# A change to a kernel

A Trainium2 kernel in raw Bass. Each change is traced through the code before it is run; then its result is given, and at the end why.

## The inputs

The reference program's inputs, by name, type and shape:

~~~text
x: float32 [32, 128, 128]
cond_512: float32 [32, 64]
itok_BxS_0_999: int32 [32, 128]
itok_BxS_0_4: int32 [32, 128]
cond_64: float32 [32, 64]
fside_Bx32_0: float32 [32, 32]
mask_BxS_ik0: int32 [32, 128]
L0_cond_k_aff_w: float32 [128, 64]
L0_cond_k_aff_b: float32 [128]
L0_cond_k_w: float32 [128, 128]
L0_cond_k_b: float32 [128]
L0_cond_o_aff_w: float32 [128, 64]
L0_cond_o_aff_b: float32 [128]
L0_cond_o_w: float32 [128, 128]
L0_cond_o_b: float32 [128]
L0_ffn_sim_matrix: float32 [128, 16]
L0_ffn_gates: float32 [16]
L0_ffn_q_proj: float32 [16, 128, 128]
L0_ffn_k_proj: float32 [16, 128, 128]
L0_ffn_v_proj: float32 [16, 128, 128]
L0_ffn_o_proj: float32 [16, 128, 128]
L1_cond_pw_g: float32 [125, 128]
L1_cond_pw_b: float32 [125, 128]
L1_cond_cp_g: float32 [5, 128]
L1_cond_cp_b: float32 [5, 128]
L1_cond_tm_g: float32 [5, 128]
L1_cond_tm_b: float32 [5, 128]
L1_cond_ms_g: float32 [3, 128]
L1_cond_ms_b: float32 [3, 128]
L1_cond_mem_W1: float32 [64, 128]
L1_cond_mem_b1: float32 [128]
L1_cond_mem_W2: float32 [128, 128]
L1_cond_mem_b2: float32 [128]
L1_cond_mem_g: float32 [128]
L1_cond_mem_be: float32 [128]
L1_cond_noi_W1: float32 [64, 128]
L1_cond_noi_b1: float32 [128]
L1_cond_noi_W2: float32 [128, 128]
L1_cond_noi_b2: float32 [128]
L1_cond_noi_g: float32 [128]
L1_cond_noi_be: float32 [128]
L1_cond_res_W1: float32 [32, 128]
L1_cond_res_b1: float32 [128]
L1_cond_res_W2: float32 [128, 128]
L1_cond_res_b2: float32 [128]
L1_cond_res_g: float32 [128]
L1_cond_res_be: float32 [128]
L1_cond_int_W1: float32 [768, 128]
L1_cond_int_b1: float32 [128]
L1_cond_int_W2: float32 [128, 128]
L1_cond_int_b2: float32 [128]
L1_cond_int_g: float32 [128]
L1_cond_int_be: float32 [128]
L1_cond_aw: float32 [6]
L1_ffn_router_w: float32 [8, 128]
L1_ffn_w_gate: float32 [8, 256, 128]
L1_ffn_w_up: float32 [8, 256, 128]
L1_ffn_w_down: float32 [8, 128, 256]
~~~

## The kernel

This version passes the check below. Parts that the changes do not touch are left out, as marked.

~~~python
from contextlib import ExitStack
from itertools import chain
import concourse.bass as bass
from concourse import mybir
F32 = mybir.dt.float32
F32R = mybir.dt.float32r
I32 = mybir.dt.int32
U32 = mybir.dt.uint32
ALU = mybir.AluOpType
ACT = mybir.ActivationFunctionType
AX = mybir.AxisListType.X
P = 128
NBATCH = 32
NTOK = NBATCH * P
TILES = 4
BLK = TILES * P
NBLK = NTOK // BLK
HEADS = 16
HD = P // HEADS
E0 = 16
E1 = 8
HID = 256
GROUP = NBLK // 2
EXPERT_ROWS = GROUP * BLK
MTILES = 2 * GROUP * BLK // P + E1 - 1
SORTED_ROWS = E1 * EXPERT_ROWS + (E1 - 1) * P
# ... lines 27 to 33 stand in the diff
RSQRT_SEED = 0x5F3759DF
NZ0 = NBLK * E0
SECOND_BANK = 5
class Signal:
    def __init__(self, sem, *names):
        self.sem, self.names, self.n = sem, names, 0
        self.place = {name: k for k, name in enumerate(names)}
    def at(self, b, name):
        return self.sem, b * len(self.names) + self.place[name] + 1
    def up(self, b, name):
        self.n += 1
        assert self.at(b, name)[1] == self.n, (name, b, self.n)
        return self.sem, 1
class Once:
    def __init__(self, engine):
        self.engine, self.reached = engine, {}
    def wait_ge(self, sem, value):
        if value > self.reached.get(id(sem), 0):
            self.engine.wait_ge(sem, value)
            self.reached[id(sem)] = value
def view(ap, offset, dims):
    return bass.AP(ap.tensor, ap.offset + offset, [list(ap.ap[0])] + dims)
def bc(ap, n):
    return ap.unsqueeze(2).broadcast_to([P, TILES, n])
def across(ap, n):
    return ap.unsqueeze(1).broadcast_to([P, TILES, n])
def weave(main, *others):
    for _ in main:
        for stage, n in others:
            for _ in range(n):
                next(stage, None)
def finish(*stages):
    while stages:
        stages = [stage for stage in stages if next(stage, False)]
def step(stage, n):
    for _ in range(n):
        next(stage, None)
def col(j):
    return slice(j * P, (j + 1) * P)
def tiles_of(ap):
    return ap.rearrange("p (t f) -> p t f", t=TILES)
def numbered(*stems):
    out = []
    for s in stems:
        out += [s] if isinstance(s, str) else [f"{s[0]}{k}" for k in range(s[1])]
    return out
NORM = ["bn0", "bn1", "bn2", "bn3", "ag0", "ag1", "ag2", "ag3", "eps", "seed",
        "a0", "b0", "y0", "a1", "b1", "y1", "a2", "b2", "y2", "shift"]
OUT_STEPS = [step for j in range(TILES) for step in (f"half{j}", f"whole{j}")]
TERM_STEPS = [step for j in range(TILES) for step in [f"x{j}"] + [f"e{E0 * j + n}" for n in range(E0)]]
XS, KEYS, TURNED, MIRROR, TOP, EXP, VALS, TOTAL, O_TURNED, OUTS, SQUARE, LOGITS = (
    -39, -36, -35, -28, -27, -26, -24, -20, -16, -15, -14, -13)
UNIT, BEST, MASK, GATE_EXP, WEIGH, W_HI, SPLIT, WT = -12, -11, -10, -9, -8, -7, -6, -5
PROD = (-34, -32, -31, -30)
SUM = (-33, -31, -30, -29)
QT, SCORES, SOFT, PT, W_OUT, VT, PV, V_SPLIT, PROJ_OUT = 16, 17, 18, 19, 20, 20, 21, 22, 23
WSPLIT = -38
STATS1, Z1, PN, F1, F2, STATS2, TAB, Z2, F0, TAB0, MIX, H2, STATS3, Z3, YT, ROWS, COPIES, ROUTER, CHOOSE, RANK, PLACE, SORT = (
# ... lines 92 to 100 stand in the diff
def build_program(nc, ins, out):
    with ExitStack() as ctx:
        build(nc, ins, out, ctx)
def build(nc, ins, out, ctx):
    def semaphore(name):
        return ctx.enter_context(nc.semaphore(name))
    def signal(name, *steps):
# ... lines 108 to 114 stand in the diff
        words = 1
        for n in shape[1:]:
            words *= n
        first = at_word.get((where, layer), 0)
        at_word[where, layer] = first + -(-words // 8) * 8
        assert at_word[where, layer] <= end_word[where], (where, name)
        byte = region[where] + 4 * first
        return nc.alloc_sbuf_tensor_at(f"{name}_l{layer}", shape, dt, offset=byte)[:], byte
    def at(where, layer, name, shape, dt=F32):
        return placed(where, layer, name, shape, dt)[0]
    def several(n, where, layer, name, shape, dt=F32):
        return [at(where, layer, f"{name}{k}", shape, dt) for k in range(n)]
    bank = [ctx.enter_context(nc.psum_tensor(f"bank{k}", [P, 512], F32))[:] for k in range(8)]
    banks4 = [tiles_of(b) for b in bank]
    const = whole("const", [P, 272])
    ident, ones, iota = const[:, 0:128], const[:, 128:256], const[:, 256:272]
    sel_raw = whole("sel_raw", [LO + E0, E0])
    x1 = whole("x1", [P, NBATCH, P])
    p0 = whole("p0", [P, 298])
    aw = whole("aw", [P, 6])
    p1 = whole("p1", [P, 1833])
# ... lines 136 to 141 stand in the diff
    H, J, O, R = "heads", "projections", "outputs", "rings"
    z = several(3, R, 0, "z", [P, BLK])
# ... lines 144 to 152 stand in the diff
    x0T.append(last_x0T)
    lg = tiles_of(bank[7][:, 0:128])[:, :, 0:E0 + 1]
    logs, ways, mask, gross = (tiles_of(bank[7][:, 128 + 64 * k:192 + 64 * k]) for k in range(4))
    w_bank = ways
    picked = tiles_of(bank[7][:, 384:416]).bitcast(U32)
    sq_p, y_p, a_p, top_p, sum_p, *pick_p = (bank[7][:, 416 + TILES * k:416 + TILES * (k + 1)] for k in range(7))
    sq_s, y_s, b_s, none, gate, inv = several(6, J, 0, "rv", [P, TILES])
    best = at(J, 0, "best", [P, TILES, 8])
    second_way, put, less, grown = several(4, J, 0, "gate", [P, TILES, E0])
    whl = several(2, J, 0, "whl", [P, TILES, LO + E0])
    sn = at(J, 0, "sn", [P, E0])
    sig_gates = at(J, 0, "sig_gates", [P, 2, E0])
    xT = several(2, H, 0, "xT", [P, BLK])
    xsT = at(H, 0, "xsT", [P, BLK])
    kT = at(H, 0, "kT", [P, BLK])
    osT = kT
    kk = at(H, 0, "kk", [P, TILES, P + P // 2])
    kd = several(2, H, 0, "kd", [P, TILES, HD, 2 * HEADS])
    prod = at(H, 0, "prod", [P, HEADS, 9, HD])
    dbl = at(H, 0, "dbl", [P, TILES, 2 * HEADS, 7])
    sc = several(2, H, 0, "sc", [P, TILES, HEADS, HEADS])
    mx = at(H, 0, "mx", [P, TILES, HEADS])
    den = several(2, H, 0, "den", [P, TILES, HEADS])
    osum = at(H, 0, "osum", [P, TILES, P])
    av, av_byte = [], []
    for k in range(4):
        ap, byte = placed(H, 0, f"av{k}", [P, QH * HD * HEADS])
        av.append(ap)
        av_byte.append(byte)
    def scratch(name, shape, byte):
        return nc.alloc_sbuf_tensor_at(name, shape, F32, offset=byte)[:]
    sq_w = scratch("sq_w", [P, 2, P], av_byte[0])
    sq_style = scratch("sq_style", [P, 2, NBATCH], av_byte[0] + 1024)
    sq_sim = scratch("sq_sim", [P, E0], av_byte[0] + 1280)
    nrm_tmp = scratch("nrm_tmp", [P, 3, 80], av_byte[1])
    aw_tmp = scratch("aw_tmp", [P, 4, 6], av_byte[1] + 960)
    p64 = scratch("p64", [64, 288], av_byte[2])
    wo = [at(O, 0, f"wo{h}", [P, E0, P], F32R) for h in ("hi", "lo")]
    pT = at(O, 0, "pT", [P, BLK])
    x0sq = pT
    w_tok = several(3, O, 0, "w_tok", [P, TILES, E0])
    qT = several(3, O, 0, "qT", [P, BLK])
# ... lines 195 to 197 left out
    oh = several(2, O, 0, "oh", [P, BLK], F32R)
    ol = several(2, O, 0, "ol", [P, BLK], F32R)
    sm = at(O, 0, "sm", [P, 4, TILES])
    w_out = several(2, O, 0, "w_out", [P, TILES, E0])
# ... lines 202 to 229 left out
    assert at_word[H, 1] <= 3 * BLK
# ... lines 231 to 234 left out
    s1T, s1T_byte = placed(H, 1, "s1T", [P, BLK])
    tabs = [at(H, 1, "tabs_hl", [LO + 8, 4, P], F32R),
            nc.alloc_sbuf_tensor_at("tabs_tmp", [LO + 8, 4, P], F32R, offset=s1T_byte)[:]]
    ids, ids_byte = zip(*(placed(H, 1, f"ids{k}", [LO + 8, BLK], I32) for k in range(2)))
    onehot = [nc.alloc_sbuf_tensor_at(f"onehot{k}", [LO + 8, BLK], F32R, offset=ids_byte[k])[:] for k in range(2)]
    pw = at(H, 1, "pw", [P, TILES, 2 * P])
    stats = several(2, H, 1, "stats", [P, TILES, 6])
    mean_var = several(2, H, 1, "mean_var", [P, TILES, 2])
    rstd = several(2, H, 1, "rstd", [P, 4, TILES])
    z1 = at(H, 1, "xn", [P, TILES, P])
    z2 = at(H, 1, "pn", [P, TILES, P])
    fT = several(3, H, 1, "fT", [P, BLK])
    gT = [fT[0], fT[1], at(H, 1, "gT", [P, BLK])]
    h2 = at(H, 1, "h2", [P, TILES, P])
    yT = at(H, 1, "yT", [P, BLK])
    yx = [at(H, 1, "yx0", [P, TILES, 2, ROW]), nc.alloc_sbuf_tensor_at(
        "yx1", [P, TILES, 2, ROW], F32, offset=x0T_last_byte)[:]]
    rl = at(H, 1, "rl", [P, TILES, E1])
    top1 = at(H, 1, "top1", [P, TILES, 8])
    topi1 = at(H, 1, "topi1", [P, TILES, 8], U32)
    r1 = at(H, 1, "r1", [P, 2, TILES])
    pick = at(H, 1, "pick", [P, 2, TILES])
    chosen = at(H, 1, "chosen", [P, 2, TILES, E1])
    marks = at(H, 1, "marks", [P, TILES + 1, E1], F32R)
    upper_r, ones_r = several(2, H, 1, "tri", [P, P], F32R)
    before = at(H, 1, "before", [P, TILES, E1])
    places = at(H, 1, "places", [P, 2, TILES, E1])
    pos_f = at(H, 1, "pos_f", [P, 2, TILES])
    pos = several(2, H, 1, "pos", [P, 2, TILES], U32)
    filled = at(H, 1, "filled", [P, E1])
    n_tiles = at(H, 1, "n_tiles", [1, E1], I32)
    tile_sum = at(H, 1, "tile_sum", [1, E1 + 1, E1])
    tile_first = at(H, 1, "tile_first", [1, E1 + 1])
    reached = at(H, 1, "reached", [1, MTILES, E1 + 1])
    tile_ix = at(H, 1, "tile_ix", [1, 3, MTILES])
    tile_row = several(2, H, 1, "tile_row", [1, MTILES], I32)
    tile_expert = several(2, H, 1, "tile_expert", [1, MTILES], I32)
    xs = several(XS_RING, R, 1, "xs", [P, ROW])
    xh = several(2, R, 1, "xh", [P, P], F32R)
    xl = several(2, R, 1, "xl", [P, P], F32R)
    sg = several(2, R, 1, "sg", [P, HID])
    hp = several(2, R, 1, "hp", [P, HID])
    hh = several(2, R, 1, "hh", [P, HID], F32R)
    hl = several(2, R, 1, "hl", [P, HID], F32R)
    res = several(RES_RING, R, 1, "res", [P, P])
    dest = at(R, 1, "dest", [P, 2 * MTILES], U32)
# ... lines 281 to 287 stand in the diff
    xT_loaded = [semaphore(f"xT_loaded{k}") for k in range(2)]
# ... lines 289 to 297 stand in the diff
    res_written = [semaphore(f"res_written{k}") for k in range(RES_RING)]
    parts_loaded = [semaphore(f"parts_loaded{k}") for k in range(GROUP)]
    out_written = semaphore("out_written")
    setup_pe = signal("setup_pe", "style", "norm")
    setup_dve = signal("setup_dve", *numbered("style", "squares", "added", "seed", ("n", 9), "sn",
                                              "sig", "awmax", "awless", "awinv", "aw", "sel"))
    setup_act = signal("setup_act", "tanh", "awexp")
    zeroed = signal("zeroed", "whl0", "whl1", "row")
    weight_hi = signal("weight_hi", "w")
    weight_lo, weight_lo_dve = signal("weight_lo", "w"), signal("weight_lo_dve", "w")
    in_act = signal("in_act", *numbered(("x", 4)))
    keys_act = signal("keys_act", *numbered(("k", 4), "kk0", "kk1", "kd0", "kd1", "dbl0", "dbl1", "mirror", "exp"))
    keys_pe = signal("keys_pe", "keys", "turned")
    prod_dve = signal("prod_dve", "p0", "s0", "p1", "s1", "p2", "s2", "p3", "s3")
    keys_dve = signal("keys_dve", "top", "less")
    total_dve = signal("total_dve", "total", "inverse")
    av_made = signal("av_made", "av")
    av_made_dve = signal("av_made_dve", "av")
    vals_dve = signal("vals_dve", *numbered(("r", 16), "scaled"))
    outs_pe = signal("outs_pe", "turned", "outs")
    outs_act = signal("outs_act", *numbered(("s", 4), ("x", 4)))
    route_act = signal("route_act", "square", "exp", "tok", "hi", "wT")
    route_pe = signal("route_pe", "logits", "turned")
    route_dve = signal("route_dve", *numbered(
        "floor0", "floor1", "seed0", "seed1", "a0", "b0", "y0", "z0", "a1", "b1", "y1", "z1", "a2", "b2", "y2", "unit",
        "log", ("top", 4), "top", ("idx", 4), "gate", "none", "less", "pick0", "pick1", "first", "second", "both", "put",
        "mask", "weigh", "sum", "inv", "w", "lo"))
    spread_made = signal("spread_made", "z")
    z_made = signal("z_made", "z")
    z_rounded = signal("z_rounded", "z")
    z_split = signal("z_split", "z")
    projected = signal("projected", "z")
    qk_ready = signal("qk_ready", "q", "k")
    attn_act = signal("attn_act", *numbered(("q", 3), ("p", 4), "pT", "vT", "hi"))
    attn_pe = signal("attn_pe", "scores", "p_turned", "v_turned", "values")
    attn_dve = signal("attn_dve", "max", "scale", "inv", "w_out", "lo")
# ... lines 334 to 345 left out
    pn_pool = signal("pn_pool", "scaled", "shifted")
# ... lines 347 to 369 left out
    def block_at(g, offset, width=1):
        b, k = divmod(g - offset, 16)
        return (b, k) if 0 <= b < NBLK and k < width else (-1, 0)
# ... lines 373 to 379 left out
    def cond_due(g, offset, stage_of):
        return stage_of(COND_AT.index(g - offset)) if g - offset in COND_AT else iter(())
# ... lines 382 to 440 left out
    w_src = [ins["w_qkv"], ins["w_o"]]
# ... lines 442 to 445 left out
    def _(e):
# ... lines 447 to 449 left out
        def setup():
            w.wait_ge(loaded["p64"], 16)
# ... lines 452 to 458 left out
            w.wait_ge(loaded["const"], 16)
            e.matmul(bank[6][:, 128:144], ones, sq_sim, start=True, stop=True).then_inc(*setup_pe.up(0, "norm"))
        def keys(b):
# ... lines 462 to 465 left out
            w.wait_ge(loaded["p0"], 16)
# ... lines 467 to 473 left out
        def values_turned(b):
            if b + 1 < NBLK:
# ... lines 476 to 481 left out
            i.then_inc(*outs_pe.up(b, "turned"))
        def outs(b):
            w.wait_ge(*outs_act.at(b, "s3"))
            e.matmul(bank[7], owT, osT, start=True, stop=True).then_inc(*outs_pe.up(b, "outs"))
# ... lines 486 to 500 left out
        def spread(n):
            b, k = divmod(n, E0)
# ... lines 503 to 508 left out
        def project_hi(n):
            b, k = divmod(n, E0)
# ... lines 511 to 526 left out
        def scores(b):
# ... lines 528 to 530 left out
            if b == NBLK - 3:
                w.wait_ge(*cond_dve.at(0, "bias"))
            elif b == NBLK - 2:
# ... lines 534 to 565 left out
        def cond_first():
            w.wait_ge(*attn_dve.at(NBLK - 4, "lo"))
            w.wait_ge(loaded["pm64"], 16)
            w.wait_ge(loaded["pm32"], 16)
# ... lines 570 to 593 left out
        def turned_1(b):
            if b > 1:
                w.wait_ge(*feat_act.at(b - 1, "s3"))
            elif b == 1:
                w.wait_ge(*route_act.at(NBLK - 1, "wT"))
            else:
                w.wait_ge(*attn_dve.at(NBLK - 3, "lo"))
# ... lines 601 to 645 left out
        def mix_due(g):
            for b, first in enumerate(COND_AT):
# ... lines 648 to 685 left out
        def rank(b):
            w.wait_ge(loaded["p2"], 16)
# ... lines 688 to 702 left out
        def load_expert(t):
            w.wait_ge(*map_dve.at(t // MTILES, "e"))
            k = e.value_load(tile_expert[t // MTILES][0:1, t % MTILES:t % MTILES + 1], min_val=0, max_val=E1 - 1)
            expert_of[t] = bass.DynSlice(k, 1)
# ... lines 707 to 729 left out
        def tile_down(t):
# ... lines 731 to 734 left out
            if t == 0:
                w.wait_ge(*out_act.at(NBLK - 1, "e63"))
# ... lines 737 to 747 left out
        for g in range(FIRST, END):
# ... lines 749 to 756 left out
            due(g, OUTS, outs)
# ... lines 758 to 804 left out
    def _(e):
# ... lines 806 to 819 left out
        def setup():
            w.wait_ge(loaded["p0"], 16)
# ... lines 822 to 848 left out
            w.wait_ge(loaded["sel"], 16)
# ... lines 850 to 894 left out
        def add_shifts(b, n):
            j, h0 = QH * n // HEADS, QH * n % HEADS
            await_av(w, b, n)
            if b > 0:
                w.wait_ge(*outs_pe.at(b - 1, "turned"))
# ... lines 900 to 974 left out
            yield True
            w.wait_ge(*s.at(b, "pick1"))
            e.tensor_tensor(second_way, across(iota, E0), bc(pick_p[1], E0), ALU.is_equal).then_inc(
                *s.up(b, "second"))
            yield True
            w.wait_ge(*s.at(b, "second"))
            e.tensor_tensor(ways, ways, second_way, ALU.add).then_inc(*s.up(b, "both"))
            yield True
            w.wait_ge(*s.at(b, "both"))
            w.wait_ge(*s.at(b, "none"))
            e.tensor_tensor(put, ways, bc(none, E0), ALU.mult).then_inc(*s.up(b, "put"))
            yield True
            w.wait_ge(*s.at(b, "put"))
            e.scalar_tensor_tensor(out=mask, in0=logs, scalar=0.0, in1=put, op0=ALU.is_gt,
                                   op1=ALU.add).then_inc(*s.up(b, "mask"))
            yield True
        def weigh(b):
            s = route_dve
            w.wait_ge(*route_act.at(b, "exp"))
            w.wait_ge(*s.at(b, "mask"))
            e.tensor_tensor(gross, grown, mask, ALU.mult).then_inc(*s.up(b, "weigh"))
            yield True
            w.wait_ge(*s.at(b, "weigh"))
            e.tensor_reduce(sum_p, gross, AX, ALU.add).then_inc(*s.up(b, "sum"))
            yield True
            w.wait_ge(*s.at(b, "sum"))
            e.reciprocal(inv, sum_p).then_inc(*s.up(b, "inv"))
            yield True
            w.wait_ge(*s.at(b, "inv"))
            e.tensor_tensor(w_bank, gross, bc(inv, E0), ALU.mult).then_inc(*s.up(b, "w"))
            yield True
        def weights_lo(b):
            w.wait_ge(*route_act.at(b, "hi"))
            wp = whl[b % 2]
            e.tensor_tensor(wp[:, :, LO:LO + E0], w_bank, wp[:, :, 0:E0], ALU.subtract).then_inc(
# ... lines 1010 to 1018 stand in the diff
                w.wait_ge(*z_split.at(n - 3, "z"))
            e.tensor_tensor(z[n % 3], x0T[b % 3], bank[3], ALU.mult).then_inc(*z_made.up(n, "z"))
        def attention_top(b):
            w.wait_ge(*attn_pe.at(b, "scores"))
            if b > 0:
                w.wait_ge(*attn_dve.at(b - 1, "lo"))
            e.tensor_reduce(sm[:, 0, :], banks4[6], AX, ALU.max).then_inc(*attn_dve.up(b, "max"))
            w.wait_ge(*attn_dve.at(b, "max"))
            e.tensor_scalar(sm[:, 1, :], sm[:, 0, :], -P ** -0.5, None, ALU.mult).then_inc(*attn_dve.up(b, "scale"))
        def attention_weights(b):
            w.wait_ge(*attn_act.at(b, "p3"))
            e.reciprocal(sm[:, 3, :], sm[:, 2, :]).then_inc(*attn_dve.up(b, "inv"))
            w.wait_ge(*attn_dve.at(b, "inv"))
            w.wait_ge(*route_act.at(b, "tok"))
            if b > 1:
                w.wait_ge(*out_dve.at(b - 2, "whole3"))
            e.tensor_tensor(w_out[b % 2], w_tok[b % 3], bc(sm[:, 3, :], E0), ALU.mult).then_inc(
                *attn_dve.up(b, "w_out"))
        def values_lo(b):
            w.wait_ge(*attn_act.at(b, "hi"))
            if b > 1:
                w.wait_ge(*out_pe.at(b - 2, "g15"))
            e.tensor_tensor(ol[b % 2], bank[6], oh[b % 2].bitcast(F32), ALU.subtract).then_inc(
                *attn_dve.up(b, "lo"))
        def add_out(b, i):
            j, half = i // 2, i % 2
            w.wait_ge(*out_act.at(b, f"e{8 * i + 7}"))
            if half == 0:
                if j > 0 or b > 0:
                    w.wait_ge(*(out_dve.at(b, f"whole{j - 1}") if j else out_dve.at(b - 1, "whole3")))
                e.tensor_reduce(terms[1][:, :, E0 // 2], terms[0], AX, ALU.add).then_inc(*out_dve.up(b, f"half{j}"))
            else:
                w.wait_ge(*out_dve.at(b, f"half{j}"))
                e.tensor_reduce(x1[:, TILES * b + j, :], terms[1], AX, ALU.add).then_inc(*out_dve.up(b, f"whole{j}"))
        def cond_weights():
            w.wait_ge(loaded["p1"], 16)
# ... lines 1055 to 1058 left out
        def cond_sum():
            w.wait_ge(*keys_pe.at(NBLK - 1, "keys"))
# ... lines 1061 to 1096 left out
        def cond_tables():
            s = cond_dve
            w.wait_ge(*s.at(0, "bias"))
            w.wait_ge(*outs_pe.at(NBLK - 1, "outs"))
            w.wait_ge(loaded["tabs"], 16)
# ... lines 1102 to 1110 left out
            w.wait_ge(loaded["p2"], 16)
# ... lines 1112 to 1153 left out
        def norm_x(b):
            w.wait_ge(*outs_pe.at(NBLK - 1, "outs"))
# ... lines 1156 to 1159 left out
        def norm_pn(b):
            w.wait_ge(*norm_act.at(b, "n1z3"))
            w.wait_ge(*pn_pool.at(b, "shifted"))
            yield from norm(norm_dve, b, "n2", z2, 0)
        def one_hot(b):
            w.wait_ge(ids_loaded[b % 2], 16 * (b // 2 + 1))
            w.wait_ge(loaded["idval"], 16)
# ... lines 1167 to 1216 left out
        def choice_weights(b):
# ... lines 1218 to 1221 left out
            elif b == 1:
                w.wait_ge(*route_act.at(NBLK - 1, "wT"))
# ... lines 1224 to 1336 left out
        for g in range(FIRST, END):
# ... lines 1338 to 1378 left out
            if g == TABLES:
# ... lines 1380 to 1391 left out
            for group in range(2):
                if g == COND_AT[GROUP * group + GROUP - 1] + PLACE:
# ... lines 1394 to 1403 left out
    def _(e):
        w = Once(e)
        def setup():
            w.wait_ge(loaded["p0"], 16)
# ... lines 1408 to 1463 left out
        def outs_scaled(b):
            w.wait_ge(*outs_pe.at(b, "turned"))
            if b > 0:
                w.wait_ge(*outs_pe.at(b - 1, "outs"))
            for j in range(TILES):
                c = TILES * b + j
                e.activation(osT[:, col(j)], bank[7][:, col(j)], ACT.Copy, bias=0.0,
                             scale=style[:, 1, c:c + 1]).then_inc(*outs_act.up(b, f"s{j}"))
        def outs_out(b):
            w.wait_ge(*outs_pe.at(b, "outs"))
            if b > 2:
                w.wait_ge(*z_made.at(E0 * (b - 2) - 1, "z"))
            for j in range(TILES):
                c = TILES * b + j
                e.activation(x0T[b % 3][:, col(j)], bank[7][:, col(j)], ACT.Identity, scale=demod[1][:, c:c + 1],
                             bias=o_b).then_inc(*outs_act.up(b, f"x{j}"))
        def square(b):
            w.wait_ge(*outs_act.at(b, "x3"))
            if b > 0:
                w.wait_ge(*route_pe.at(b - 1, "logits"))
            if b > 2:
                w.wait_ge(*attn_pe.at(b - 3, "values"))
            e.activation(x0sq, x0T[b % 3], ACT.Square).then_inc(*route_act.up(b, "square"))
        def route_exp(b):
            w.wait_ge(*route_dve.at(b, "less"))
            if b > 0:
                w.wait_ge(*route_dve.at(b - 1, "weigh"))
            e.activation(grown, less, ACT.Exp).then_inc(*route_act.up(b, "exp"))
        def weights_hi(b):
            w.wait_ge(*zeroed.at(0, "whl1"))
            w.wait_ge(*route_dve.at(b, "w"))
            if b > 2:
                w.wait_ge(*attn_dve.at(b - 3, "w_out"))
            e.activation(w_tok[b % 3], w_bank, ACT.Copy).then_inc(*route_act.up(b, "tok"))
            if b > 1:
                w.wait_ge(*route_pe.at(b - 2, "turned"))
            e.activation(whl[b % 2][:, :, 0:E0].bitcast(F32R), w_bank, ACT.Copy).then_inc(
                *route_act.up(b, "hi"))
        def weights_copied(b):
            w.wait_ge(*route_pe.at(b, "turned"))
            if b > 1:
                w.wait_ge(*spread_made.at(E0 * (b - 1) - 1, "z"))
# ... lines 1506 to 1514 stand in the diff
        def attention_in(b):
            if b == 0:
                await_weights(w)
            else:
                w.wait_ge(*attn_pe.at(b - 1, "v_turned"))
            for i in range(3):
                w.wait_ge(*(qk_ready.at(b, ("q", "k")[i]) if i < 2 else projected.at(E0 * b + E0 - 1, "z")))
                e.activation(qT[i], bank[i], ACT.Copy).then_inc(*attn_act.up(b, f"q{i}"))
        def soft(b):
            w.wait_ge(*attn_dve.at(b, "scale"))
            if b > 0:
                w.wait_ge(*attn_pe.at(b - 1, "values"))
            for j in range(TILES):
                e.activation(pexp[:, j, :], bank[6][:, col(j)], ACT.Exp, scale=P ** -0.5, bias=sm[:, 1, j:j + 1],
                             accum_out=sm[:, 2, j:j + 1]).then_inc(*attn_act.up(b, f"p{j}"))
        def p_copied(b):
            w.wait_ge(*attn_pe.at(b, "p_turned"))
            w.wait_ge(*route_pe.at(min(b + 2, NBLK - 1), "logits"))
            if b > 0:
                w.wait_ge(*attn_pe.at(b - 1, "values"))
            e.activation(pT, bank[6], ACT.Copy).then_inc(*attn_act.up(b, "pT"))
        def v_copied(b):
            w.wait_ge(*attn_pe.at(b, "v_turned"))
            e.activation(v_tok.rearrange("p t h -> p (t h)"), bank[6], ACT.Copy).then_inc(*attn_act.up(b, "vT"))
        def values_hi(b):
            w.wait_ge(*attn_pe.at(b, "values"))
            if b > 1:
                w.wait_ge(*out_pe.at(b - 2, "g15"))
            e.activation(oh[b % 2], bank[6], ACT.Copy).then_inc(*attn_act.up(b, "hi"))
        def weigh_out(b, k):
            j, four = k // 4, k % 4
            ob = out_bank(b, k)
            w.wait_ge(*attn_dve.at(b, "w_out"))
            if b > 0 or k > 3:
                n = 8 * b + k // 2 - 2
                w.wait_ge(*out_dve.at(n // 8, ("half", "whole")[n % 2] + str(n % 8 // 2)))
            if four == 0:
                w.wait_ge(loaded["x1"], 16)
                e.activation(terms[0][:, :, E0 // 2], x1[:, TILES * b + j, :], ACT.Copy).then_inc(
                    *out_act.up(b, f"x{j}"))
            w.wait_ge(*out_pe.at(b, f"g{k}"))
            for i in range(4):
                n = 4 * four + i
                e.activation(terms[four // 2][:, :, n % 8], ob[:, col(i)], ACT.Copy, bias=0.0,
                             scale=w_out[b % 2][:, j, n:n + 1]).then_inc(*out_act.up(b, f"e{4 * k + i}"))
        def cond_hidden():
            w.wait_ge(*cond_pe.at(0, "first"))
            w.wait_ge(loaded["p1"], 16)
            w.wait_ge(*keys_pe.at(NBLK - 1, "keys"))
# ... lines 1564 to 1575 left out
        def normalised_x(b):
            w.wait_ge(*norm_dve.at(b, "n1shift"))
            if b > 0:
                w.wait_ge(*pn_pool.at(b - 1, "scaled"))
# ... lines 1580 to 1626 left out
        def rows_copied(b):
# ... lines 1628 to 1630 left out
            elif b == 1:
                w.wait_ge(*route_act.at(NBLK - 1, "wT"))
# ... lines 1633 to 1649 left out
        def result(t):
            w.wait_ge(*downed.at(t, "t"))
            if t >= RES_RING:
                w.wait_ge(res_written[t % RES_RING], 16 * (t // RES_RING))
            e.activation(res[t % RES_RING], bank[4][:, 0:P], ACT.Copy, bias=0.0,
# ... lines 1655 to 1686 left out
                weight1(g - PARTS)
            t = tile_at(g, 0)
            if t >= 0:
                tile_rounded(t)
            t = tile_at(g, 1)
            if t >= 0:
                silu(t)
            t = tile_at(g, 2)
            if t >= 0:
                hidden_rounded(t)
            t = tile_at(g, 3)
            if t >= 0:
                result(t)
            cond_due(g, RANK, choice_tanh)
            cond_due(g, Z3, normalised_out)
            cond_due(g, Z2, normalised_pn)
            cond_due(g, Z1, normalised_x)
            cond_due(g, YT, y_out)
            cond_due(g, F1, features_1)
            cond_due(g, F2, features_2)
            cond_due(g, F0, features_0)
            cond_due(g, MIX, mlp_in)
            cond_due(g, COPIES, rows_copied)
    @block.gpsimd
    def _(e):
        w = Once(e)
        def weight(c):
            which, first, width = w_parts[c]
            hi, lo = (h[:, first:first + width] for h in w_flat[which])
            w.wait_ge(*weight_hi.at(c, "w"))
            e.tensor_tensor(lo, stage[c % 4][:, 0:width], hi.bitcast(F32), ALU.subtract).then_inc(
                *weight_lo.up(weight_count(c)[0], "w"))
        def av_product(b, n):
            dst, p, v = av_terms(b, n)
            w.wait_ge(*keys_act.at(b, "exp"))
            if 16 * b + n >= 4:
# ... lines 1723 to 1731 stand in the diff
            e.tensor_tensor(zl[n % RING], z[n % 3], zh[n % RING].bitcast(F32), ALU.subtract).then_inc(
                *z_split.up(n, "z"))
# ... lines 1734 to 1749 stand in the diff
            w.wait_ge(*pn_pool.at(b, "scaled"))
            e.tensor_tensor(z2, z2, pw[:, :, P:2 * P], ALU.add).then_inc(*pn_pool.up(b, "shifted"))
        def rows(b):
            w.wait_ge(loaded["p2"], 16)
            if b > 1:
                w.wait_ge(rows_written[b - 2], 16 * 2 * TILES)
            elif b == 1:
                w.wait_ge(*route_act.at(NBLK - 1, "wT"))
            e.tensor_copy(yx[b % 2][:, :, :, P], dest_rows[:, 2 * TILES * b:2 * TILES * (b + 1)].rearrange(
                "p (t k) -> p t k", k=2)).then_inc(*rows_pool.up(b, "dest"))
        def sort(b, j):
            w.wait_ge(rows_zeroed[b // GROUP], 16)
            w.wait_ge(*rows_pool.at(b, "dest"))
            w.wait_ge(*y_act.at(b, "second"))
            w.wait_ge(*pick_dve.at(b, "pos"))
            w.wait_ge(*weights_dve.at(b, "w1"))
            for k in range(2):
                e.indirect_dma_start(sorted_rows[b // GROUP], bass.IndirectOffsetOnAxis(
                    ap=pos[b % 2][:, k, j:j + 1], axis=0), yx[b % 2][:, j, k, :], None).then_inc(rows_written[b], 16)
        def split_part(n):
            raw, hi, lo = part1(n)
            w.wait_ge(*ff_hi.at(n, "w"))
            e.tensor_tensor(lo, raw, hi.bitcast(F32), ALU.subtract).then_inc(*ff_lo.up(n // 2, "w"))
        def spread_results(t):
            w.wait_ge(*dest_made.at(t, "t"))
            w.wait_ge(*weighed.at(t, "t"))
            e.indirect_dma_start(planes, bass.IndirectOffsetOnAxis(ap=dest[:, t:t + 1], axis=0),
                                 res[t % RES_RING], None).then_inc(res_written[t % RES_RING], 16)
# ... lines 1778 to 1788 stand in the diff
                weight(g - WSPLIT)
            b, k = block_at(g, VALS - 1, 8)
            if b >= 0:
                for n in (2 * k, 2 * k + 1):
                    if not av_on_dve(b, n):
# ... lines 1794 to 1803 stand in the diff
            if 0 <= g - PARTS < E1 and (g - PARTS) % 2 == 1:
                split_part(g - PARTS)
    @block.sync
    def _(e):
        w = Once(e)
        def load_x(b):
            if b > 1:
                w.wait_ge(*in_act.at(b - 2, "x3"))
            e.dma_start(xT[b % 2], ins["xT"][:, b * BLK:(b + 1) * BLK]).then_inc(xT_loaded[b % 2], 16)
        def load_weight(c):
            which, first, width = w_parts[c]
            if c >= 4:
                await_weight(w, c - 4)
            e.dma_start(stage[c % 4][:, 0:width], w_src[which][:, first:first + width]).then_inc(w_loaded[c % 4], 16)
        def load_ids(b):
# ... lines 1819 to 1834 stand in the diff
            e.dma_start(sorted_rows[group].rearrange("(p n) d -> p n d", n=n),
                        zero_row.unsqueeze(1).broadcast_to([P, n, ROW])).then_inc(rows_zeroed[group], 16)
        def load_experts(n):
            w.wait_ge(*projected.at(NZ0 - 1, "z"))
            e.dma_start(part1(n)[0], ins["w_ff"][:, n, :]).then_inc(ff_loaded[n], 16)
        def load_tile(t):
            group = t // MTILES
            for b in range(GROUP * group, GROUP * (group + 1)):
                w.wait_ge(rows_written[b], 16 * 2 * TILES)
            w.wait_ge(*projected.at(NZ0 - 1, "z"))
            w.wait_ge(*map_dve.at(group, "row"))
            if t >= XS_RING:
                w.wait_ge(*weighed.at(t - XS_RING, "t"))
            row = e.value_load(tile_row[group][0:1, t % MTILES:t % MTILES + 1], min_val=0, max_val=SORTED_ROWS - P)
            e.dma_start(xs[t % XS_RING], sorted_rows[group][bass.DynSlice(row, P), :]).then_inc(
                xs_loaded[t % XS_RING], 16)
        def load_parts(b):
            last = MTILES * (b // GROUP + 1) - 1
            w.wait_ge(*out_dve.at(NBLK - 1, "whole3"))
            for k in range(RES_RING):
                w.wait_ge(res_written[k], 16 * ((last - k) // RES_RING + 1))
            if b >= GROUP:
                w.wait_ge(*x_added.at(b - GROUP, "second"))
            for k in range(2):
                first = PAD_ROWS + k * NTOK + b * BLK
                e.dma_start(parts[b % GROUP][:, k, :, :], planes[first:first + BLK, :].rearrange(
                    "(t p) d -> p t d", t=TILES)).then_inc(parts_loaded[b % GROUP], 16)
        def store(b):
# ... lines 1863 to 1869 stand in the diff
        load_x(0)
        e.dma_start(sel_raw, ins["c_sel"]).then_inc(loaded["sel"], 16)
        for c in range(4):
            load_weight(c)
# ... lines 1874 to 1891 stand in the diff
        w.wait_ge(*keys_pe.at(NBLK - 1, "keys"))
        e.dma_start(pm64, ins["pm64"]).then_inc(loaded["pm64"], 16)
        e.dma_start(pm32, ins["pm32"]).then_inc(loaded["pm32"], 16)
        w.wait_ge(*outs_pe.at(NBLK - 1, "outs"))
# ... lines 1896 to 1902 stand in the diff
                    load_experts(n)
# ... lines 1904 to 1911 stand in the diff
                if g == TILES_AT[1] + ADD_A - 6:
                    load_parts(i)
                if g == TILES_AT[1] + ADD_A + 4 * i + 3:
                    store(i)
        for b in range(GROUP, NBLK):
            load_parts(b)
        for b in range(GROUP, NBLK):
            store(b)
        e.wait_ge(out_written, 16 * NBLK)
def layout(np, v):
    f = {k: np.asarray(a) for k, a in v.items()}
    cat = np.concatenate
    z = np.float32(0)
    def rows(a, n):
        return np.broadcast_to(a.reshape(1, -1), (n, a.size))
    def column(a):
        return a.reshape(-1, 1)
    x = f["x"]
    ins = {
        "xT": x.reshape(NTOK, P).T,
        "x_tok": x.transpose(1, 0, 2),
        "p64": cat([f["L0_cond_k_aff_w"].T, f["L0_cond_o_aff_w"].T, f["cond_512"].T], 1),
        "p0": cat([f["L0_cond_k_w"].T, f["L0_cond_o_w"].T, column(f["L0_cond_k_aff_b"]), column(f["L0_cond_k_b"]),
                   column(f["L0_cond_o_aff_b"]), column(f["L0_cond_o_b"]), rows(f["L0_ffn_gates"], P),
                   rows(f["L1_cond_aw"], P), f["L0_ffn_sim_matrix"]], 1),
        "w_qkv": np.stack([f["L0_ffn_q_proj"], f["L0_ffn_k_proj"], f["L0_ffn_v_proj"]], 1)
                   .transpose(2, 0, 1, 3).reshape(P, -1),
        "w_o": f["L0_ffn_o_proj"].transpose(1, 0, 2).reshape(P, -1),
        "w_ff": cat([f["L1_ffn_w_gate"].transpose(2, 0, 1), f["L1_ffn_w_up"].transpose(2, 0, 1),
                     f["L1_ffn_w_down"].reshape(E1, P, 2, P).transpose(3, 0, 2, 1).reshape(P, E1, HID)], 2),
    }
    pre = "L1_cond_"
    mlps = ("mem", "noi", "res")
    ins["p1"] = cat(
        [f[pre + "int_W1"].reshape(6, P, P).transpose(1, 0, 2).reshape(P, -1), f[pre + "int_W2"],
         f["L1_ffn_router_w"].T, rows(f[pre + "int_b2"], P)]
# ... lines 1948 to 1952 left out
    ids = np.zeros((LO + 8, NTOK), f["itok_BxS_0_4"].dtype)
# ... lines 1954 to 1956 left out
    ins["tabs"], ins["ids"] = tabs, ids
    token, tile = np.arange(NTOK).reshape(NBLK * TILES, P).T, np.arange(MTILES)
    first_row = np.arange(E1) * EXPERT_ROWS
    lower9 = (np.arange(E1)[None, :] < np.arange(E1 + 1)[:, None]).astype(np.float32)
    ins["p2"] = cat(
        [np.triu(np.ones((P, P)), 1), rows(first_row, P),
         rows(first_row - (P - 1), P), rows(tile, P), np.zeros((P, 40 - MTILES)), rows(lower9, P),
         PAD_ROWS + np.stack([token, token + NTOK], 2).reshape(P, -1),
         np.arange(2 * MTILES)[None, :] * P + np.arange(P)[:, None],
         np.zeros((P, 152 - 2 * MTILES))], 1).astype(np.float32)
    ins["pw"] = cat([f[pre + "pw_g"], f[pre + "pw_b"]], 1)
    ins["tok_ids"] = f["itok_BxS_0_999"].T
    ins["pm64"] = cat([f[pre + "mem_W1"], f[pre + "noi_W1"], f["cond_512"].T, f["cond_64"].T], 1)
    ins["pm32"] = cat([f[pre + "res_W1"], f["fside_Bx32_0"].T], 1)
    ins["c_const"] = cat([np.eye(P), np.ones((P, P)), np.broadcast_to(np.arange(16.0), (P, 16))], 1) \
# ... lines 1972 to 1977 left out
    ins["c_sel"], ins["c_idval"] = sel, val
    return {k: np.ascontiguousarray(a) for k, a in ins.items()}
def kernel(**inputs):
# ... lines 1981 to 1985 left out
    ins = {k: nc.dram_tensor("in_" + k, a.shape, mybir.dt.from_np(a.dtype), kind="ExternalInput").ap()
           for k, a in arrays.items()}
    out = nc.dram_tensor("out_0", (NBATCH, P, P), F32, kind="ExternalOutput").ap()
    build_program(nc, ins, out)
    r = run_bass_kernel_spmd(nc, [{"in_" + k: a for k, a in arrays.items()}], core_ids=[0])
    return r.results[0]["out_0"]
~~~

## The check

Each version is built for the chip and then run in the instruction-level simulator with its race detector on. The run must end, and the outputs must be finite and agree with the reference within bounds. A version can fail by a data race, a semaphore race, a deadlock, NaN or inf, wrong values, a read of memory that it has not written, or a refusal by the build. The simulator fills memory that was never written with NaN and refuses most reads of bytes that still belong to an earlier tile.

## Change 1, to the kernel above

~~~diff
--- before.py
+++ after.py
@@ -27,7 +27,7 @@
 PAD_ROWS = 2 * MTILES * P
 ROW = P + 2
 XS_RING = 10
-RES_RING = 8
+RES_RING = 20
 RING = 3
 QH = 4
 LO = 32
@@ -92,9 +92,6 @@
     0, 1, 2, 2, 3, 4, 4, 5, 6, 7, 8, 9, 10, 11, 12, 13, 14, 15, 15, 16, 16, 18)
 COND_AT = (102, 110, 118, 126, 136, 144, 152, 160)
 AW, MLP, TABLES, PARTS = 40, 87, 98, 129
-AHEAD = 13
-GATHERS = {-37: (13,), -36: (14,), -35: (15,), -34: (16,), -33: (17,), -32: (18,), -16: (19, 20), -15: (21, 22),
-           -14: (23, 24), -13: (25, 26), -12: (27, 28), -11: (29, 30), -10: (31,)}
 TILES_AT = (150, 189)
 ADD_A, ADD_B = 14, MTILES + 4
 FIRST, END = XS, TILES_AT[1] + MTILES + 8
@@ -108,7 +105,7 @@
         return Signal(semaphore(name), *steps)
     def whole(name, shape, dt=F32):
         return ctx.enter_context(nc.sbuf_tensor(name, shape, dt))[:]
-    end_word = {"heads": 11712, "projections": 14976, "outputs": 9296, "rings": 6656, "terms": 2304}
+    end_word = {"heads": 11712, "projections": 14976, "outputs": 9296, "rings": 6656}
     region = {name: nc.bump_sbuf(4 * words)[0] for name, words in end_word.items()}
     at_word = {}
     def placed(where, layer, name, shape, dt=F32):
@@ -136,6 +133,7 @@
     tabs_raw = whole("tabs_raw", [LO + 8, 3, P])
     idval = whole("idval", [LO + 8, 1])
     tok_ids = whole("tok_ids", [P, NBATCH], I32)
+    terms = [whole(f"terms{k}", [P, P, E0 // 2 + 1]) for k in range(2)]
     wT = [whole(f"wT{k}", [LO + E0, BLK], F32R) for k in range(2)]
     style = whole("style", [P, 2, NBATCH])
     norms = whole("norms", [P, 80])
@@ -144,9 +142,6 @@
     zh = several(RING, R, 0, "zh", [P, BLK], F32R)
     zl = several(RING, R, 0, "zl", [P, BLK], F32R)
     sel = at(R, 0, "sel", [LO + E0, E0, P], F32R)
-    terms = several(2, "terms", 0, "terms", [P, P, E0 // 2 + 1])
-    pw_stage = several(4, R, "pw", "pw_stage", [P, TILES, 2 * P]) + several(2, "terms", "pw", "pw_stage",
-                                                                           [P, TILES, 2 * P])
     wqkv = [at(J, 0, f"wqkv{h}", [P, E0, 3, P], F32R) for h in ("hi", "lo")]
     x0T = several(2, J, 0, "x0T", [P, BLK])
     last_x0T, x0T_last_byte = placed(J, 0, "x0T2", [P, BLK])
@@ -281,7 +276,6 @@
     parts = several(GROUP, O, 1, "parts", [P, 2, TILES, P])
     zero_row = whole("zero_row", [P, ROW])
     sorted_rows = [nc.dram_tensor(f"sorted{k}", (SORTED_ROWS, ROW), F32, kind="Internal").ap() for k in range(2)]
-    pw_rows = nc.dram_tensor("pw_rows", (NTOK, 2 * P), F32, kind="Internal").ap()
     planes = nc.dram_tensor("planes", (PAD_ROWS + 2 * NTOK, P), F32, kind="Internal").ap()
     loaded = {n: semaphore("ld_" + n) for n in ("const", "p64", "p0", "sel", "x1", "p1", "tabs", "idval", "tok",
                                                 "pm64", "pm32", "p2")}
@@ -289,9 +283,7 @@
     w_loaded = [semaphore(f"w_loaded{k}") for k in range(4)]
     ff_loaded = [semaphore(f"ff_loaded{k}") for k in range(E1)]
     ids_loaded = [semaphore(f"ids_loaded{k}") for k in range(2)]
-    pw_gathered = [semaphore(f"pw_gathered{k}") for k in range(NBLK)]
-    pw_stored = [semaphore(f"pw_stored{k}") for k in range(NBLK)]
-    pw_loaded = semaphore("pw_loaded")
+    pw_loaded = [semaphore(f"pw_loaded{k}") for k in range(NBLK)]
     rows_zeroed = [semaphore(f"rows_zeroed{k}") for k in range(2)]
     rows_written = [semaphore(f"rows_written{k}") for k in range(NBLK)]
     xs_loaded = [semaphore(f"xs_loaded{k}") for k in range(XS_RING)]
@@ -1010,9 +1002,6 @@
                 *route_dve.up(b, "lo"))
         def scale_input(n):
             b = n // E0
-            if n == 0:
-                for k in range(NBLK):
-                    w.wait_ge(pw_stored[k], 16)
             w.wait_ge(*spread_made.at(n, "z"))
             w.wait_ge(*outs_act.at(b, "x3"))
             if n >= 3:
@@ -1506,9 +1495,6 @@
             e.activation(wT[b % 2], bank[7][0:LO + E0, :], ACT.Copy).then_inc(*route_act.up(b, "wT"))
         def round_z(n):
             w.wait_ge(*z_made.at(n, "z"))
-            if n == 0:
-                for k in range(NBLK):
-                    w.wait_ge(pw_stored[k], 16)
             if n >= RING:
                 w.wait_ge(*z_used(n - RING))
             e.activation(zh[n % RING], z[n % 3], ACT.Copy).then_inc(*z_rounded.up(n, "z"))
@@ -1723,9 +1709,6 @@
                 w.wait_ge(*vals_dve.at(b if n >= 4 else b - 1, f"r{(n - 4) % 16}"))
             e.tensor_tensor(dst, p, v, ALU.mult).then_inc(*av_made.up(av_count(b, n)[0], "av"))
         def split_z(n):
-            if n == 0:
-                for k in range(NBLK):
-                    w.wait_ge(pw_stored[k], 16)
             w.wait_ge(*z_rounded.at(n, "z"))
             if n >= RING:
                 w.wait_ge(*z_used(n - RING))
@@ -1734,16 +1717,17 @@
         def tables_zeroed():
             w.wait_ge(*keys_pe.at(NBLK - 1, "keys"))
             e.memset(tabT, 0.0).then_inc(*tab_zeroed.up(0, "tabT"))
-        def gather(c):
-            b, j = divmod(c, TILES)
+        def fetch(b, half):
             w.wait_ge(loaded["tok"], 16)
-            if b >= len(pw_stage):
-                w.wait_ge(pw_stored[b - len(pw_stage)], 16)
-            e.indirect_dma_start(pw_stage[b % len(pw_stage)][:, j, :], None, ins["pw"], bass.IndirectOffsetOnAxis(
-                ap=tok_ids[:, c:c + 1].bitcast(U32), axis=0)).then_inc(pw_gathered[b], 16)
+            if b > 0:
+                w.wait_ge(*pn_pool.at(b - 1, "shifted"))
+            for j in (2 * half, 2 * half + 1):
+                c = TILES * b + j
+                e.indirect_dma_start(pw[:, j, :], None, ins["pw"], bass.IndirectOffsetOnAxis(
+                    ap=tok_ids[:, c:c + 1].bitcast(U32), axis=0)).then_inc(pw_loaded[b], 16)
         def pathway(b):
             w.wait_ge(*norm_act.at(b, "n1z3"))
-            w.wait_ge(pw_loaded, 16 * (b + 1))
+            w.wait_ge(pw_loaded[b], 16 * TILES)
             if b > 0:
                 w.wait_ge(*feat_pe.at(b - 1, "t0"))
             e.tensor_tensor(z2, z1, pw[:, :, 0:P], ALU.mult).then_inc(*pn_pool.up(b, "scaled"))
@@ -1778,11 +1762,7 @@
         for k in range(2):
             e.memset(whl[k], 0.0).then_inc(*zeroed.up(0, f"whl{k}"))
         e.memset(zero_row, 0.0).then_inc(*zeroed.up(0, "row"))
-        for c in range(AHEAD):
-            gather(c)
         for g in range(FIRST, END):
-            for c in GATHERS.get(g, ()):
-                gather(c)
             if 0 <= g + 1 < NZ0:
                 split_z(g + 1)
             if 0 <= g - WSPLIT < len(w_parts) and not weight_on_dve(g - WSPLIT):
@@ -1794,10 +1774,17 @@
                         av_product(b, n)
             if g == MLP:
                 tables_zeroed()
+            if g == TABLES:
+                w.wait_ge(*outs_pe.at(NBLK - 1, "outs"))
+                fetch(0, 0)
+                fetch(0, 1)
             cond_due(g, PN, pathway)
             cond_due(g, CHOOSE, rows)
             for j in range(TILES):
                 cond_due(g, SORT + j, lambda b: sort(b, j))
+            for half in range(2):
+                if g - PN - 1 - half in COND_AT[:-1]:
+                    fetch(COND_AT.index(g - PN - 1 - half) + 1, half)
             t = tile_at(g, 4)
             if t >= 0:
                 spread_results(t)
@@ -1819,16 +1806,6 @@
             if b > 1:
                 w.wait_ge(*feat_pe.at(b - 2, "mixed"))
             e.dma_start(ids[b % 2], ins["ids"][:, b * BLK:(b + 1) * BLK]).then_inc(ids_loaded[b % 2], 16)
-        def store_pathway(b):
-            w.wait_ge(pw_gathered[b], 16 * TILES)
-            e.dma_start(pw_rows[b * BLK:(b + 1) * BLK, :].rearrange("(t p) d -> p t d", t=TILES),
-                        pw_stage[b % len(pw_stage)]).then_inc(pw_stored[b], 16)
-        def load_pathway(b):
-            w.wait_ge(pw_stored[b], 16)
-            if b > 0:
-                w.wait_ge(*pn_pool.at(b - 1, "shifted"))
-            e.dma_start(pw, pw_rows[b * BLK:(b + 1) * BLK, :].rearrange("(t p) d -> p t d", t=TILES)).then_inc(
-                pw_loaded, 16)
         def clear(group):
             w.wait_ge(*zeroed.at(0, "row"))
             n = SORTED_ROWS // P
@@ -1863,7 +1840,6 @@
             rows = slice(TILES * b, TILES * (b + 1))
             w.wait_ge(*x_added.at(b, "second"))
             e.dma_start(out[rows, :, :].rearrange("b p d -> p b d"), x1[:, rows, :]).then_inc(out_written, 16)
-        e.dma_start(tok_ids, ins["tok_ids"]).then_inc(loaded["tok"], 16)
         e.dma_start(const, ins["c_const"]).then_inc(loaded["const"], 16)
         e.dma_start(p64, ins["p64"]).then_inc(loaded["p64"], 16)
         e.dma_start(p0, ins["p0"]).then_inc(loaded["p0"], 16)
@@ -1874,18 +1850,14 @@
         load_x(1)
         for c in range(4, len(w_parts)):
             load_weight(c)
-            if c in (9, 12, 15, 18):
-                store_pathway((c - 9) // 3)
         e.dma_start(x1, ins["x_tok"]).then_inc(loaded["x1"], 16)
         e.dma_start(p1, ins["p1"]).then_inc(loaded["p1"], 16)
         e.dma_start(tabs_raw, ins["tabs"]).then_inc(loaded["tabs"], 16)
         e.dma_start(idval, ins["c_idval"]).then_inc(loaded["idval"], 16)
+        e.dma_start(tok_ids, ins["tok_ids"]).then_inc(loaded["tok"], 16)
         for b in range(2, NBLK):
             load_x(b)
-            if b == 2:
-                for k in range(4, NBLK):
-                    store_pathway(k)
-            if b == 4:
+            if b == 3:
                 clear(0)
             if b == 5:
                 clear(1)
@@ -1896,7 +1868,6 @@
         e.dma_start(p2, ins["p2"]).then_inc(loaded["p2"], 16)
         load_ids(0)
         load_ids(1)
-        load_pathway(0)
         for g in range(MLP, END):
             if g == PARTS - 1:
                 for n in range(E1):
@@ -1904,8 +1875,6 @@
             t = tile_at(g, -4)
             if t >= 0:
                 load_tile(t)
-            if g - PN - 1 in COND_AT[:-1]:
-                load_pathway(COND_AT.index(g - PN - 1) + 1)
             if g - MIX - 1 in COND_AT[:-2]:
                 load_ids(COND_AT.index(g - MIX - 1) + 2)
             for i in range(GROUP):
~~~

### Trace

1. Hunks in diff order, without judgement.
- `RES_RING` goes from 8 to 20: list `res`, list `res_written`, moduli in `result`, `spread_results`, `load_parts`; `dest` moves.
- `AHEAD` and `GATHERS` go.
- The `"terms"` region of 2304 words goes; `terms` becomes two `whole` tensors.
- `pw_stage` (six buffers over R and terms) and the DRAM tensor `pw_rows` go.
- `pw_gathered`, `pw_stored` and the single `pw_loaded` go; eight `pw_loaded[b]` come.
- The `pw_stored` waits leave `scale_input`, `round_z` and `split_z`.
- `gather` becomes `fetch(b, half)`, writing `pw` directly; `pathway` waits `pw_loaded[b]` at 64.
- The gpsimd loop calls `fetch` at `TABLES` and at `COND_AT + PN + 1 + half`.
- On sync, `store_pathway` and `load_pathway` go, the `tok_ids` load moves later, and `clear(0)` moves from b = 4 to b = 3.

2. Space in region R, layer 1. NBLK = 4096/512 = 8, GROUP = 4, MTILES = 2*4*512/128 + 7 = 39. `xs` is 130 words, rounded to 136, times 10 = 1360. `xh`, `xl`: 256 each, to 1872. `sg`, `hp`, `hh`, `hl`: 512 each, to 3920. `res`: 20*128 = 2560, to 6480. `dest`: 78 words rounded to 80, to 6560. The limit is 6656, so the assert in `placed` holds with 96 words spare. Layer 0 is 3*512*3 + 2048 = 6656, unchanged.

3. Space elsewhere. The old terms region took 2304*4 = 9216 bytes per partition; two `whole` tensors of 128*9 words take 2*4608 = 9216. The total stays level. Semaphores: 12 more `res_written`, 17 pathway ones removed, 8 added, so net +3. The printed arrays of semaphores come to about 81 and each signal adds one. The unprinted signals keep the sum from being exact.

4. Do the larger `res` and the moved `dest` overwrite live layer-0 data? Words 4608 to 6656 of R are `sel`. `res[8]` to `res[19]` cover 4944 to 6480, and `dest` covers 6480 to 6558, in `sel` blocks 14 and 15. `result(t)` waits `downed.at(t, "t")`; a tile begins with `load_tile`, which waits `projected.at(NZ0 - 1, "z")`. The last spread feeds the last z, which feeds that projection, so `sel` has had its last reader. `dest` is per tile by `dest_made.at(t, "t")`; its writer's lines are left out. It already lay inside `sel` at 4944, with the same writer. Block 14 instead of block 2 would matter only if that writer ran between those spreads, and `row` maps and xs data come after the projections in `load_tile`. No printed line shows an early write.

5. Ring counts for `res`. There are 78 tiles. t = 0 to 19 wait nothing; t = 20 waits `res_written[0]` at 16; t = 77 waits `res_written[17]` at 48, after tiles 17, 37 and 57. A slot's next scatter follows `result`, which follows the full count of the slot's former one, so two scatters never share a semaphore in flight. That is what the DMA page warns of, and it is avoided.

6. `load_parts`. Group 0, last = 38: k = 0 to 18 give (38-k)//20 + 1 = 2, for tiles k and k+20; k = 19 gives 1, tile 19 alone, since tile 39 belongs to group 1. Group 1, last = 77: k = 0 to 17 give 4 (17, 37, 57, 77); k = 18 gives 59//20 + 1 = 3 (18, 38, 58); k = 19 gives 3 (19, 39, 59). All 78 are covered. Reads of `planes` remain after every scatter of their group.

7. Is `pw` free when `fetch(0, 0)` writes it? `pw` lies in H layer 1, over layer-0 attention buffers. Its exact offset needs lines left out, but if those between the assert and `s1T` place nothing more there, `at_word[H, 1] <= 3 * BLK` before `s1T`, `tabs_hl` and two `ids` bounds its start by 1536 + 4*512 = 3584 and its end by 4608. At that upper bound it overlays `kd` (2816 to 4864). Lower starts could meet `kk`. The loop has `w.wait_ge(*outs_pe.at(NBLK - 1, "outs"))` before both calls. The last `outs` reads `osT`, and depends on `turned`, the value sums, `exp` and the products that read `kd`. The removed `load_pathway(0)` stood behind the same wait on sync. Closed by that quoted wait.

8. Fetch of later blocks. PN = 2, so at g = COND_AT[b] + 2 gpsimd issues `pathway(b)`, and at +3 and +4 `fetch(b+1, 0)` and `fetch(b+1, 1)`. b = 0: pathway at 104, fetches at 105 and 106, pathway(1) at 112. Middle, b = 3: pathway at 128, fetches at 129 and 130, pathway(4) at 138. Last fetches: 152 + 3 = 155 and 156, pathway(7) at 162. Queue order alone would not protect `pw`, because Q7 cores and DMAs are not ordered by it. `w.wait_ge(*pn_pool.at(b - 1, "shifted"))` does; "shifted" itself waits "scaled", so both halves of `pw` have been read. `Once` skips the repeat for half 1 on the same engine, which has already passed that value.

9. Read after write on `pw`: four gathers each add 16 to `pw_loaded[b]`, and `pathway` waits 16*4 = 64. Only the full sum can pass, so sharing among the four is safe. Each b has its own semaphore.

10. Operands. `pw[:, j, :]` is [128, 256], as wide as a row of `ins["pw"]`; the index `tok_ids[:, c:c + 1].bitcast(U32)` has the same form as before, issued from gpsimd, which handles indirect DMA. c = 4b + j is the same token column that `"(t p) d -> p t d"` delivered through `pw_rows`. Values agree.

11. Does the later `tok_ids` load, or the wait at g = 98, make a cycle? Sync reaches the load after the weights and `x1`, `p1`, `tabs`, `idval`; gpsimd needs it first at g = 98. Outs of block 7 is at g = 16*7 - 15 = 97. PE up to there needs split z of about 97, issued by gpsimd at g = 96, and gpsimd at 98 has issued up to split 99 before waiting. Sync's weight and x waits concern work far earlier. No cycle appears.

12. Removed waits. The `pw_stored` waits in `scale_input`, `round_z` and `split_z` guarded z, zh and zl against `pw_stage`; no staging buffer remains. `terms` now has its own bytes. Their remaining waits on `spread_made`, `z_made`, `z_rounded` and `z_used` stay.

13. `clear(0)` at b = 3 still waits `zeroed.at(0, "row")`, and gpsimd issues that memset before its loop. `sort` waits `rows_zeroed[b // GROUP]`. The shift in time changes no order.

14. Weighing. The space sum, ring counts, gather counts and queue order all close. The riskiest new access is the gather into `pw`, closed at the start by the wait on `outs` of block 7 and later by "shifted" of the previous block. What remains open is only in left-out lines, mainly the `dest` writer. The forecast is a pass.

Verdict before the run: it passes the check (chance of passing: 91 in 100).

### Result

The version passed the check. It also gave the right result on a Trainium2 chip.

## Why change 1 passed

A near version failed with a data race:

~~~text
RaceCondition: Single-core race (core 0)
WRITE(pw_l1_143) without proper synchronization with prior op READ(kd1_l0_85) which is Pool instruction #216, but this WRITE is only synchronized with Pool instructions through #212. The current op is SDMA packets on SWDGE queue 0 (qPoolDynamic) engines 0,1,2,3,4,5,6,7,8,9,10,11,12,13,14,15 (#0 on engine 0).
Prior Instruction I-15591 :  PL TensorTensor wait:S[vals_dve]>=115 out=[dt.float32@av0_l0_94_set:[[512, 128], [1, 512]]] in=[dt.float32@sc1_l0_89_set:[[1024, 128], [16, 4], [0, 8], [1, 16]], dt.float32@kd1_l0_85_set:[[1024, 128], [1, 4], [32, 8], [1, 16]]] op=AluOpType.mult  update:S[av_made]++1
[cut]
~~~

From that version to this one:

~~~diff
--- before.py
+++ after.py
@@ -1775,4 +1775,6 @@
             if g == MLP:
                 tables_zeroed()
+            if g == TABLES:
+                w.wait_ge(*outs_pe.at(NBLK - 1, "outs"))
                 fetch(0, 0)
                 fetch(0, 1)
~~~

`pw` lies over the layer-0 attention buffers, so the first gather into it could most easily break the kernel. The message names the pair: `WRITE(pw_l1_143)` against `READ(kd1_l0_85)`.

In the near version both first fetches stood under `if g == MLP`, at g = 87. Just before, at 16*7 - 25 = 87, Pool issues `av_product` for block 7. The reader in the message waits `S[vals_dve]>=115`. With 17 names per block, 115 = 17*6 + 13 is `r12` of block 6, which `av_product(7, 0)` awaits. That product is Pool instruction #216, and the write was synchronized only through #212. Products up to n = 15, at g = 94, had not even been issued.

The rule comes from the message: Pool issuing a product before a gather does not order the product's read before the SDMA write. The GPSIMD page agrees: completion gates only what waits on the instruction's semaphore.

Here g is 98 and `w.wait_ge(*outs_pe.at(NBLK - 1, "outs"))` precedes `fetch(0, 0)`. The lines tying `turned` to the last value sums are not printed; the clean run indicates that the chain holds. Later fetches wait for `pn_pool.at(b - 1, "shifted")`. The kernel before the change kept `load_pathway(0)` behind the same `outs` wait, on sync.

The trace in hindsight. Step 7 decided the case: it found the overlap of `pw` with `kd` and the wait that covers it. Its bound on the start of `pw` assumes that the left-out lines between the assert and `s1T` place nothing more there. Its link from `turned` back to the products also rests on left-out lines. The message confirms the overlap with `kd1`. Recounted: `kd1` begins at word 3840, and `pw` is 1024 words long, so it starts above 2816.

Step 4 left the writer of `dest` open, and step 3 the full semaphore count. The clean simulator run and the right chip result leave no sign of trouble in either.

To carry over. When a gather from the Pool queue starts to fill a buffer laid over another phase's buffers, find the last reader of those bytes, Pool compute instructions included. Then, for a compute reader, check that a semaphore wait or an explicit drain before the gather covers that reader's completion, since issue order does not.
